# A change to a kernel

A Trainium2 kernel in raw Bass. Each change is traced through the code before it is run; then its result is given, and at the end why.

## The inputs

From the reference program:

~~~python
kernel_name = 'mk_vit_tower_postln_d2_tok_img256_r4_44db8b'
~~~

The reference program's inputs, by name, type and shape:

~~~text
x: float32 [32, 64, 64, 2]
L0_tok_t: float32 [64]
L0_tok_mean_t: float32 [32, 64, 2]
L0_tok_gamma_t: float32 [32, 64, 1]
L0_attn_W_in: float32 [256, 64]
L0_attn_W_xproj: float32 [48, 128]
L0_attn_W_dt: float32 [128, 16]
L0_attn_b_dt: float32 [128]
L0_attn_A_log_f: float32 [128, 16]
L0_attn_A_log_b: float32 [128, 16]
L0_attn_D_f: float32 [128]
L0_attn_D_b: float32 [128]
L0_attn_W_global: float32 [256, 256]
L0_attn_b_global: float32 [256]
L0_attn_W_gate: float32 [256, 256]
L0_attn_b_gate: float32 [256]
L0_attn_W_out: float32 [64, 256]
L0_ffn_route_id: int32 [64]
L0_ffn_Wi: float32 [128, 64]
L0_ffn_bi: float32 [128]
L0_ffn_Wr: float32 [2, 16, 128, 128]
L0_ffn_br: float32 [2, 16, 128]
L0_ffn_Ws: float32 [2, 1, 128, 128]
L0_ffn_bs: float32 [2, 1, 128]
L0_ffn_Wo: float32 [64, 128]
L0_ffn_bo: float32 [64]
L1_attn_Wq: float32 [64, 64]
L1_attn_Wk: float32 [64, 64]
L1_attn_Wv: float32 [64, 64]
L1_ffn_gate_w: float32 [64, 16]
L1_ffn_gate_b: float32 [16]
L1_ffn_w1: float32 [16, 64, 128]
L1_ffn_b1: float32 [16, 128]
L1_ffn_w2: float32 [16, 128, 64]
L1_ffn_b2: float32 [16, 64]
L1_ffn_gamma: float32 [64]
L1_ffn_beta: float32 [64]
~~~

## The kernel

This version passes the check below. Parts that the changes do not touch are left out, as marked.

~~~python
from contextlib import ExitStack
import math
import numpy as np
import concourse.bass as bass
from concourse import mybir
F32 = mybir.dt.float32
F32R = mybir.dt.float32r
BF16 = mybir.dt.bfloat16
I32 = mybir.dt.int32
U32 = mybir.dt.uint32
ALU = mybir.AluOpType
ACT = mybir.ActivationFunctionType
AX_X = mybir.AxisListType.X
P = 128
B, L, D = 32, 64, 64
TOK = B * L
TILES = TOK // P
BANK = 512
CHUNKS = TOK // BANK
C = 32
FEAT = 4
DI, NS, DR = 128, 16, 16
HALF = TOK // 2
HB = B // 2
NL, E, HID = 2, 16, 128
GROUPS = 64
GT = TOK // GROUPS
EPS = 1e-5
LN_ROW = 2.0 ** -10
LN_SCALE = LN_ROW ** 2
LN_CLAMP = 2.0 ** 70
LN_OVERFLOW = 2.0 ** 128 * LN_SCALE
OBS_W, SA, SC = 1500.0, 20.0, 90.0
CENTERS = ((5.0, 6.0), (-5.0, -6.0))
LOG_2PI = float(np.log(2.0 * np.pi))
def bass_vit_tower(nc, t, out):
    ctx = ExitStack()
    with ctx:
        sems = {}
        def sem(name):
            if name not in sems:
                sems[name] = ctx.enter_context(nc.semaphore(name))
            return sems[name]
        def sb(name, shape, dt=F32):
            return ctx.enter_context(nc.sbuf_tensor(name, shape, dt))
        ident = sb("ident", [P, P])
        cvec = sb("cvec", [P, 5])
        tmask = sb("tmask", [P, 16])
        gam = sb("gam", [P, 4, C])
        mx = sb("mx", [P, 4, C])
        my = sb("my", [P, 4, C])
# ... lines 52 to 84 left out
        tiny = sb("tiny", [P, 128 + 8])
        coefs = sb("coefs", [P, 2, 4 * C])
        stats = sb("stats", [P, 4, TILES])
        finite = sb("finite", [P, TILES])
        h = sb("h", [P, TILES, D])
        centered = sb("centered", [P, TILES, D])
        with nc.sbuf_tensor("featT", [P, 2, 4, P], F32R) as featT:
            pass
        squares = sb("squares", [P, TILES, D])
        arena = sb("arena", [P, 21 * 1024 + 256])
        K = 1024
        def view(at, shape, parts=P):
            n = int(np.prod(shape))
            v = arena[0:parts, at:at + n]
            if len(shape) == 2:
                v = v.rearrange("p (a b) -> p a b", a=shape[0])
            if len(shape) == 3:
                v = v.rearrange("p (a b c) -> p a b c", a=shape[0], b=shape[1])
            return v
        xin = view(0, [TILES, L, 2])
        feat = view(2 * K, [2, D, FEAT])
        parts = view(2 * K + 512, [2, 4, 2 * D])
        shifted = view(4 * K, [2, 32, C])
        logmax = view(6 * K, [TILES, D])
        expsum = view(7 * K, [TILES, D])
        obstacle = view(8 * K, [TILES, D])
        dx2 = view(9 * K, [2, 2, 2 * D])
        dy2 = view(9 * K + 512, [2, 2, 2 * D])
        below = view(10 * K, [2, 2, 2 * D])
        soft = view(10 * K + 512, [2, 2, 2 * D])
        V = view(14 * K, [TILES, D])
        xysq = centered[:].rearrange("p t d -> p (t d)")[:, 0:4 * D].rearrange("p (j t k) -> p j t k", j=2, k=2)
        table = view(15 * K, [NL, E, HID])
        VT = view(15 * K, [TOK], D)
# ... lines 119 to 156 left out
        with nc.sbuf_tensor("blockdiag", [P, 2, 4, 16, C], F32R) as blockdiag:
            pass
        with nc.sbuf_tensor("scanbufs", [P, 4, HALF], F32) as scanbufs:
# ... lines 160 to 163 left out
        with nc.sbuf_tensor("wsel", [HID, NL, GROUPS, HID], F32) as wsel:
# ... lines 165 to 168 left out
        ps = ctx.enter_context(nc.psum_tensor("ps", [P, 8, BANK], F32))
        def banks(a, b, parts=P):
            return ps[0:parts, a:b, :].rearrange("p b n -> p (b n)")
        def rows(bank):
            return banks(bank, bank + 2).rearrange("p (t d) -> p t d", d=D)
        block = ctx.enter_context(nc.Block())
        @block.sync
        def _(sp):
            def load(dst, name, group):
                sp.dma_start(dst, t[name]).then_inc(sem(group), 16)
            load(xin, "x", "x_loaded")
            load(gam[:], "gam", "coef_loaded")
            load(mx[:], "mx", "coef_loaded")
            load(my[:], "my", "coef_loaded")
            load(cvec[:], "cvec", "coef_loaded")
            load(tmask[:], "tmask", "coef_loaded")
            load(ident[:], "ident", "ident_loaded")
# ... lines 186 to 217 left out
            load(iota16[:], "iota16", "moe_loaded")
            sp.wait_ge(sem("routes_loaded"), 16)
            sp.wait_ge(sem("table_ready"), NL)
            with sp.register("route") as reg:
                with sp.Fori(0, GROUPS) as g:
# ... lines 223 to 227 left out
            sp.wait_ge(sem("y_done"), 4)
            load(w1[0:D], "w1", "moe_loaded")
            load(w1[D:P], "w1", "moe_loaded")
            sp.wait_ge(sem("final_ready"), 1)
            sp.dma_start(out.rearrange("(t p) d -> p t d", p=P), h[:]).then_inc(sem("stored"), 16)
            sp.wait_ge(sem("stored"), 16)
        @block.gpsimd
        def _(pool):
            step = [0]
            def link(ins):
                step[0] += 1
                ins.then_inc(sem("pool_step"), 1)
                pool.wait_ge(sem("pool_step"), step[0])
            pool.memset(feat[:, :, :, 3:4], 1.0).then_inc(sem("feat_const"), 1)
            pool.wait_ge(sem("x_loaded"), 16)
            pool.wait_ge(sem("feat_const"), 1)
            with pool.Fori(0, TILES // 2) as i:
                def build(j):
                    src = xin[:, bass.ds(i * 2 + j, 1), :, :].rearrange("p a t k -> p (a t) k")
                    pool.tensor_tensor(xysq[:, j], src, src, ALU.mult).then_inc(sem("pool_squared"), 1)
                    pool.wait_ge(sem("pool_squared"), i * 2 + j + 1)
                    pool.tensor_tensor(feat[:, j, :, 0:1], xysq[:, j, :, 0:1], xysq[:, j, :, 1:2],
                                       ALU.add).then_inc(sem("feat_built"), 1)
                    pool.tensor_copy(feat[:, j, :, 1:3], src).then_inc(sem("feat_built"), 1)
                def low(j):
                    pool.wait_ge(sem("high_ready"), i * 2 + j + 1)
                    pool.tensor_tensor(parts[:, j, :, D:2 * D], feat[:, j].rearrange("p t f -> p (t f)")
                                       .rearrange("p (q r) -> p q r", q=4), parts[:, j, :, 0:D],
                                       ALU.subtract).then_inc(sem("low_ready"), 1)
                    pool.wait_ge(sem("low_ready"), i * 2 + j + 1)
                build(0)
                build(1)
                low(0)
                low(1)
                w = dx2[:, 0].rearrange("p k n -> p (k n)")
                dd = dy2[:, 0].rearrange("p k n -> p (k n)")
                bl = below[:, 0].rearrange("p k n -> p (k n)")
                sf = soft[:, 0].rearrange("p k n -> p (k n)")
                pool.wait_ge(sem("obs_squared"), i * 4 + 4)
                pool.nop(nofuse=True)
                pool.tensor_scalar(w, w, SA, None, ALU.mult).then_inc(sem("obs_step"), 1)
                pool.wait_ge(sem("obs_step"), i * 3 + 1)
                pool.tensor_tensor(dd, w, dd, ALU.add).then_inc(sem("obs_d"), 1)
                pool.wait_ge(sem("obs_d"), i + 1)
                pool.nop(nofuse=True)
                pool.tensor_scalar(bl, dd, -SC, 0.0, ALU.add, ALU.min).then_inc(sem("obs_step"), 1)
                pool.wait_ge(sem("obs_step"), i * 3 + 2)
                pool.wait_ge(sem("obs_ln"), i + 1)
                pool.tensor_tensor(sf, sf, bl, ALU.subtract).then_inc(sem("obs_step"), 1)
                pool.wait_ge(sem("obs_step"), i * 3 + 3)
                pool.tensor_tensor(obstacle[:, bass.ds(i * 2, 2), :].rearrange("p a t -> p (a t)"), soft[:, 0, 0, :],
                                   soft[:, 0, 1, :], ALU.add).then_inc(sem("obs_done"), 1)
                pool.wait_ge(sem("obs_done"), i + 1)
            pool.wait_ge(sem("mamba_loaded"), 7 * 16)
            pool.tensor_copy(sel[:], sel32[:].unsqueeze(2).broadcast_to([96, 32, P])).then_inc(sem("sel_ready"), 1)
            for half in range(2):
                with pool.Fori(0, NS // 2) as n2:
                    for j in range(2):
                        pool.wait_ge(sem("B_copied"), n2 * 2 + (half * NS + j + 1))
                        for d in range(2):
                            pool.wait_ge(sem(f"scanned{d}"), n2 * 2 + (half * NS + j + 1))
                        pool.tensor_tensor(dBu[j], Bcopy[j], du[:, half * HALF:(half + 1) * HALF], ALU.mult)\
                            .then_inc(sem("dBu_ready"), 1)
# ... lines 291 to 301 left out
        def _(act):
            def layernorm_part(n):
                act.wait_ge(sem("centered"), n)
                act.activation(squares[:], squares[:] if n == 1 else centered[:], ACT.Square, scale=LN_ROW)\
                   .then_inc(sem("squared"), 1)
                act.wait_ge(sem("varsum"), n)
                act.activation(stats[:, 3, :], stats[:, 2, :], ACT.Sqrt, bias=cvec[:, 4:5],
                               scale=1.0 / D).then_inc(sem("rooted"), 1)
            act.preload_act_table_set("natural_log_exp_and_others")
            act.wait_ge(sem("coef_loaded"), 5 * 16)
            act.activation(tiny[:, 0:4 * C], gam[:].rearrange("p a b -> p (a b)"), ACT.Ln)\
               .then_inc(sem("lng_ready"), 1)
            act.wait_ge(sem("coefs_ready"), 1)
            act.activation(coefs[:, 1, :].bitcast(F32R), coefs[:, 0, :], ACT.Copy).then_inc(sem("coefs_high"), 1)
            act.wait_ge(sem("x_loaded"), 16)
            act.wait_ge(sem("centers_ready"), 1)
            with act.Fori(0, TILES // 2) as i:
                for k in range(2):
                    for a, dst in enumerate((dx2, dy2)):
                        at = 128 + 2 * k + a
                        act.activation(dst[:, 0, k, :].rearrange("p (a t) -> p a t", a=2),
                                       xin[:, bass.ds(i * 2, 2), :, a], ACT.Square,
                                       bias=tiny[:, at:at + 1]).then_inc(sem("obs_squared"), 1)
                for j in range(2):
                    act.wait_ge(sem("feat_built"), (i * 2 + j) * 2 + 2)
                    act.wait_ge(sem("parts_free"), i * 2 + j + 1)
                    act.activation(parts[:, j, :, 0:D].bitcast(F32R), feat[:, j].rearrange("p t f -> p (t f)")
                                   .rearrange("p (q r) -> p q r", q=4), ACT.Copy).then_inc(sem("high_ready"), 1)
                for j in range(2):
                    act.wait_ge(sem("feat_turned"), i * 2 + j + 1)
                    act.wait_ge(sem("featT_free"), i * 2 + j + 1)
                    act.activation(featT[:, j], ps[:, 4 + j, :].rearrange("p (a n) -> p a n", a=4),
                                   ACT.Copy).then_inc(sem("featT_ready"), 1)
                    for g in range(2):
                        act.wait_ge(sem("shifted"), (i * 2 + j) * 2 + (g + 1 + 2))
                        act.activation(shifted[:, g], shifted[:, g], ACT.Exp).then_inc(sem("exp_ready"), 1)
                    if j == 0:
                        sf = soft[:, 0].rearrange("p k n -> p (k n)")
                        act.wait_ge(sem("obs_d"), i + 1)
                        act.activation(sf, dy2[:, 0].rearrange("p k n -> p (k n)"), ACT.Abs, bias=tiny[:, 132:133])\
                           .then_inc(sem("obs_e"), 1)
                        act.wait_ge(sem("obs_e"), i * 2 + 1)
                        act.activation(sf, sf, ACT.Exp, scale=-1.0).then_inc(sem("obs_e"), 1)
                        act.wait_ge(sem("obs_e"), i * 2 + 2)
                        act.activation(sf, sf, ACT.Ln, bias=1.0).then_inc(sem("obs_ln"), 1)
                act.wait_ge(sem("obs_done"), i + 1)
            act.wait_ge(sem("expsum_ready"), 2 * TILES)
            act.activation(expsum, expsum, ACT.Ln).then_inc(sem("lnsum_ready"), 1)
            act.wait_ge(sem("V_turned"), 1)
            act.wait_ge(sem("routed_loaded"), NL * GROUPS * 16)
            act.activation(VT[:, 0:HALF], banks(4, 6, D), ACT.Copy).then_inc(sem("VT_a"), 1)
            act.wait_ge(sem("mamba_loaded"), 7 * 16)
            act.activation(Aneg[:], Aneg[:], ACT.Exp).then_inc(sem("A_exp"), 1)
            for c in range(CHUNKS):
                act.wait_ge(sem("xz_done"), c + 1)
# ... lines 357 to 366 left out
            act.wait_ge(sem("sp_abs"), 1)
            act.activation(spa, spa, ACT.Exp, scale=-1.0).then_inc(sem("sp_e"), 1)
            act.wait_ge(sem("sp_e"), 1)
            act.activation(spa, spa, ACT.Ln, bias=1.0).then_inc(sem("sp_ln"), 1)
            act.wait_ge(sem("A_ready"), 1)
            act.wait_ge(sem("du_ready"), 1)
            act.wait_ge(sem("scanned0"), 2)
            act.wait_ge(sem("scanned1"), 2)
            for half in range(2):
                dl = delta[:, half * HALF:(half + 1) * HALF].rearrange("p (b l) -> p b l", l=L)
                with act.Fori(0, NS // 2) as n2:
                    for j in range(2):
                        k = half * NS + j
                        act.wait_ge(sem("Bn_ready"), n2 * 2 + (k + 1))
                        act.wait_ge(sem("dBu_ready"), n2 * 2 + (k + 1))
                        act.activation(Bcopy[j], banks(0, 2), ACT.Copy).then_inc(sem("B_copied"), 1)
                        for d in range(2):
                            act.wait_ge(sem(f"scanned{d}"), n2 * 2 + (k + 2))
# ... lines 385 to 443 left out
        def _(pe):
            def turn_rows(src, name):
                for i in range(TILES):
                    mm = pe.transpose(ps[0:D, 4 + i // 4, (i % 4) * P:(i % 4) * P + P], src[:, i, :], ident[:])
                mm.then_inc(sem(name), 1)
            pe.wait_ge(sem("ident_loaded"), 16)
            pe.nop().then_inc(sem("parts_free"), 2)
            pe.nop().then_inc(sem("featT_free"), 2)
            pe.nop().then_inc(sem("shifted"), 2)
            pe.wait_ge(sem("blockdiag_ready"), 2)
            with pe.Fori(0, TILES // 2) as i:
                for j in range(2):
                    pe.wait_ge(sem("low_ready"), i * 2 + j + 1)
                    for q in range(4):
                        mm = pe.transpose(ps[:, 4 + j, q * P:(q + 1) * P], parts[:, j, q, :], ident[:])
                    mm.then_inc(sem("feat_turned"), 1)
                    pe.wait_ge(sem("feat_turned"), i * 2 + j + 1)
                    pe.nop().then_inc(sem("parts_free"), 1)
                for j in range(2):
                    pe.wait_ge(sem("featT_ready"), i * 2 + j + 1)
                    for g in range(2):
                        pe.wait_ge(sem("shifted"), (i * 2 + j) * 2 + g + 1)
                        for b in range(2):
                            for part in range(2):
                                mm = pe.matmul(ps[:, 2 * g + b, :], featT[:, j, 2 * g + b, :],
                                               blockdiag[:, part, 2 * g + b].rearrange("p a c -> p (a c)"),
                                               start=(part == 0), stop=(part == 1))
                        mm.then_inc(sem("lp_done"), 1)
                    pe.wait_ge(sem("lp_done"), (i * 2 + j) * 2 + 2)
                    pe.nop().then_inc(sem("featT_free"), 1)
# ... lines 474 to 494 left out
            def spread(row, half, bank, name):
                for q in range(2):
                    mm = pe.matmul(ps[:, bank + q, :], sel[:, row, :],
                                   planes[:, half * HALF + q * BANK:half * HALF + (q + 1) * BANK],
                                   start=True, stop=True)
                mm.then_inc(sem(name), 1)
            def accumulate(d):
                for q in range(2):
                    mm = pe.matmul(ps[:, 4 + 2 * d + q, :], ident[:], hC[d][:, q * BANK:(q + 1) * BANK],
                                   start=False, stop=False, skip_group_check=True)
                mm.then_inc(sem(f"y_added{d}"), 1)
# ... lines 506 to 512 left out
            for half in range(2):
# ... lines 514 to 522 left out
                if half:
                    pe.wait_ge(sem("B_copied"), k)
                spread(0, half, 0, "Bn_ready")
                if half:
                    pe.wait_ge(sem("hC_ready1"), k)
                spread(NS, half, 2, "Cn_ready")
                with pe.Fori(0, NS - 1) as n:
                    pe.wait_ge(sem("B_copied"), n + k + 1)
                    spread(bass.ds(n + 1, 1), half, 0, "Bn_ready")
                    pe.wait_ge(sem("hC_ready0"), n + k + 1)
                    pe.wait_ge(sem("hC_ready1"), n + k + 1)
                    spread(bass.ds(n + NS + 1, 1), half, 2, "Cn_ready")
                    accumulate(0)
                    accumulate(1)
                pe.wait_ge(sem("hC_ready0"), k + NS)
                accumulate(0)
                pe.wait_ge(sem("hC_ready1"), k + NS)
                accumulate(1)
# ... lines 541 to 630 left out
                def first(e):
                    pe.wait_ge(sem("z_free"), c * E + e + 1)
                    for part in range(2):
                        mm = pe.matmul(ps[:, e % 4, :], w1s[:, part, e, :], xs[:, bass.ds(c * BANK, BANK)],
                                       start=(part == 0), stop=(part == 1))
                    mm.then_inc(sem("z_done"), 1)
                def second(e):
                    pe.wait_ge(sem("hr_ready"), c * E + e + 1)
                    pe.nop().then_inc(sem("z_free"), 1)
                    if e % 2 == 0:
                        pe.wait_ge(sem("pair_free"), c * (E // 2) + (e // 2 + 1))
                    for q in range(4):
                        at = (e % 2) * 256 + q * D
                        mm = pe.matmul(ps[:, 4 + (e // 2) % 2, at:at + D], hr[:, e % 4, q * P:(q + 1) * P],
                                       w2[:, e, :], start=True, stop=True)
                    mm.then_inc(sem("eo_done"), 1)
# ... lines 647 to 653 left out
        def _(dve):
            step = [0]
            def link(ins):
                step[0] += 1
                ins.then_inc(sem("dve_step"), 1)
                dve.wait_ge(sem("dve_step"), step[0])
            def event(ins, name, n):
                ins.then_inc(sem(name), 1)
                dve.wait_ge(sem(name), n)
            def over_rows(x):
                return x.unsqueeze(2).broadcast_to([P, TILES, D])
            def over_tiles(x):
                return x.unsqueeze(1).broadcast_to([P, TILES, D])
# ... lines 667 to 690 left out
            for k, cc in enumerate((-CENTERS[0][0], -CENTERS[0][1], -CENTERS[1][0], -CENTERS[1][1], -SC)):
                link(dve.memset(tiny[:, 128 + k:129 + k], cc))
            dve.memset(stats[:, 3, 0:1], 0.0).then_inc(sem("centers_ready"), 1)
            dve.wait_ge(sem("coef_loaded"), 5 * 16)
            fl = lambda x: x.rearrange("p a b -> p (a b)")
            G, MX, MY = fl(gam[:]), fl(mx[:]), fl(my[:])
            W = coefs[:, 0, :]
            T1, T2 = (fl(squares[:])[:, k * 128:(k + 1) * 128] for k in range(2))
            link(dve.tensor_scalar(W, MX, cvec[:, 1:2], cvec[:, 0:1], ALU.mult, ALU.add))
            link(dve.scalar_tensor_tensor(W, MY, cvec[:, 2:3], W, ALU.mult, ALU.add))
            link(dve.tensor_tensor(T1, MX, MX, ALU.mult))
            link(dve.tensor_tensor(T2, MY, MY, ALU.mult))
            link(dve.tensor_tensor(T1, T1, T2, ALU.add))
            link(dve.scalar_tensor_tensor(W, T1, cvec[:, 3:4], W, ALU.mult, ALU.add))
            link(dve.tensor_tensor(T1, G, G, ALU.mult))
            link(dve.reciprocal(T2, T1))
            link(dve.tensor_tensor(W, W, T2, ALU.mult))
            dve.wait_ge(sem("lng_ready"), 1)
            link(dve.tensor_scalar(T1, tiny[:, 0:4 * C], 4.0, 2.0 * LOG_2PI, ALU.mult, ALU.add))
            event(dve.scalar_tensor_tensor(W, T1, cvec[:, 3:4], W, ALU.mult, ALU.add), "coefs_ready", 1)
            dve.wait_ge(sem("coefs_high"), 1)
            link(dve.tensor_tensor(W, W, coefs[:, 1, :], ALU.subtract))
            for part in range(2):
                src = coefs[:, 1 - part, :].rearrange("p (q c) -> p q c", q=4)
                for q in range(4):
# ... lines 716 to 722 left out
            with dve.Fori(0, TILES // 2) as i:
                def shift(j, g):
                    n = j * 2 + g
                    src = banks(2 * g, 2 * g + 2).rearrange("p (t c) -> p t c", c=C)
                    m = logmax[:, bass.ds(i * 2 + j, 1), g * 32:g * 32 + 32].rearrange("p a t -> p (a t)")
                    dve.wait_ge(sem("lp_done"), i * 4 + n + 1)
                    dve.tensor_reduce(m, src, AX_X, ALU.max).then_inc(sem("max_ready"), 1)
                    dve.wait_ge(sem("max_ready"), i * 4 + (n + 1))
                    dve.tensor_tensor(shifted[:, g], src, m.unsqueeze(2).broadcast_to([P, 32, C]),
                                      ALU.subtract).then_inc(sem("shifted"), 1)
                def total(j, g):
                    dve.wait_ge(sem("exp_ready"), i * 4 + j * 2 + g + 1)
                    s = expsum[:, bass.ds(i * 2 + j, 1), g * 32:g * 32 + 32].rearrange("p a t -> p (a t)")
                    dve.tensor_reduce(s, shifted[:, g], AX_X, ALU.add).then_inc(sem("expsum_ready"), 1)
                    dve.wait_ge(sem("expsum_ready"), i * 4 + j * 2 + g + 1)
                shift(0, 0)
                shift(0, 1)
                total(0, 0)
                shift(1, 0)
                total(0, 1)
                shift(1, 1)
                total(1, 0)
                total(1, 1)
            dve.wait_ge(sem("obs_done"), TILES // 2)
            dve.wait_ge(sem("lnsum_ready"), 1)
            link(dve.tensor_tensor(logmax, logmax, expsum, ALU.add))
            link(dve.tensor_scalar(logmax, logmax, -math.log(C), None, ALU.add))
            event(dve.scalar_tensor_tensor(V, obstacle, OBS_W, logmax, ALU.mult, ALU.add), "V_ready", 1)
            dve.wait_ge(sem("V_turned"), 1)
            dve.wait_ge(sem("routed_loaded"), NL * GROUPS * 16)
            dve.tensor_copy(VT[:, HALF:TOK], banks(6, 8, D)).then_inc(sem("VT_b"), 1)
            dve.wait_ge(sem("A_exp"), 1)
# ... lines 755 to 786 left out
                        dve.wait_ge(sem("Cn_ready"), n2 * 2 + (at + 1))
# ... lines 788 to 791 left out
                        dve.wait_ge(sem("hC_ready0"), n2 * 2 + (at + 1))
                        dve.wait_ge(sem("hC_ready1"), n2 * 2 + (at + 1))
# ... lines 794 to 892 left out
def kernel(**inputs):
# ... lines 894 to 898 left out
    def by_feature(x):
        x = np.repeat(x.T.reshape(4, 16, 1, C), FEAT, axis=2).reshape(4, D, C).transpose(1, 0, 2)
        return c(np.concatenate([x, x], 0))
    def everywhere(x, parts=P):
        return c(np.broadcast_to(x, (parts, x.size)))
    f = np.arange(P) % FEAT
    cvec = np.zeros((P, 5), np.float32)
    cvec[f == 0, 0] = -0.5
    cvec[f == 1, 1] = 1.0
    cvec[f == 2, 2] = 1.0
    cvec[f == 3, 3] = -0.5
    cvec[:, 4] = EPS * LN_SCALE
    tmask = ((np.arange(P) // FEAT) % 16)[:, None] == np.arange(16)
    m, n = np.arange(P)[:, None] % L, np.arange(L)[None, :]
    arrays = {
        "x": c(a["x"].reshape(TILES, P, L, 2).transpose(1, 0, 2, 3)),
        "gam": by_feature(a["L0_tok_gamma_t"][:, :, 0]),
        "mx": by_feature(a["L0_tok_mean_t"][:, :, 0]),
        "my": by_feature(a["L0_tok_mean_t"][:, :, 1]),
# ... lines 918 to 927 left out
        "sel32": np.tile(np.eye(32, dtype=np.float32), (3, 1)),
# ... lines 929 to 956 left out
    tensors = {k: nc.dram_tensor(f"in_{k}", x.shape, _mybir.dt.from_np(x.dtype), kind="ExternalInput").ap()
               for k, x in arrays.items()}
    out = nc.dram_tensor("out_h", (TOK, D), _mybir.dt.float32, kind="ExternalOutput").ap()
# ... lines 960 to 963 left out
~~~

## The check

Each version is built for the chip and then run in the instruction-level simulator with its race detector on. The run must end, and the outputs must be finite and agree with the reference within bounds. A version can fail by a data race, a semaphore race, a deadlock, NaN or inf, wrong values, a read of memory that it has not written, or a refusal by the build. The simulator fills memory that was never written with NaN and refuses most reads of bytes that still belong to an earlier tile. The race detector takes semaphore waits and drains, with what follows from them, as order. Queue order serves between TensorE's matmuls and transposes, except in the row-tile case below; on another engine it does not order a compute instruction's write after an earlier compute instruction's read, whatever the distance. It also counts as data races, when nothing orders them, two engines on one PSUM bank and 32-partition quadrant, reads included; two matmuls from different row tiles of one tiling mode into one bank and quadrant; and two Pool instructions in which different Q7 cores both read or both write the same 16 partitions, the cores being counted from each operand's start partition. A wait on an engine's compute instruction covers its earlier compute instructions. Most reads of SBUF or PSUM bytes last written under another tensor's name are refused, padding included.

## Change 1, to the kernel above

~~~diff
--- before.py
+++ after.py
@@ -18,13 +18,18 @@
 BANK = 512
 CHUNKS = TOK // BANK
 C = 32
-FEAT = 4
+GROUP_T = 16
+TG = D // GROUP_T
+ROUND = 2 * P
+ROUNDS = TOK // ROUND
 DI, NS, DR = 128, 16, 16
 HALF = TOK // 2
 HB = B // 2
 NL, E, HID = 2, 16, 128
 GROUPS = 64
 GT = TOK // GROUPS
+COEF_LOADS = 6
+PICKS = GROUPS // (ROUNDS - 2)
 EPS = 1e-5
 LN_ROW = 2.0 ** -10
 LN_SCALE = LN_ROW ** 2
@@ -44,11 +49,13 @@
         def sb(name, shape, dt=F32):
             return ctx.enter_context(nc.sbuf_tensor(name, shape, dt))
         ident = sb("ident", [P, P])
-        cvec = sb("cvec", [P, 5])
+        cvec = sb("cvec", [P, 3])
         tmask = sb("tmask", [P, 16])
-        gam = sb("gam", [P, 4, C])
-        mx = sb("mx", [P, 4, C])
-        my = sb("my", [P, 4, C])
+        gam = sb("gam", [P, TG, C])
+        mean = sb("mean", [P, TG, C])
+        gam_t = sb("gam_t", [D, C])
+        mean_t = sb("mean_t", [D, 2, C])
+        ones3 = sb("ones3", [3, P], BF16)
         WinT = sb("WinT", [D, 2 * DI])
         WxT = sb("WxT", [DI, 48])
         WdtT = sb("WdtT", [DR, DI])
@@ -86,10 +93,10 @@
         coefs = sb("coefs", [P, 2, 4 * C])
         stats = sb("stats", [P, 4, TILES])
         finite = sb("finite", [P, TILES])
+        with nc.sbuf_tensor("features", [P, 2, TG, ROUND], F32R) as features:
+            pass
         h = sb("h", [P, TILES, D])
         centered = sb("centered", [P, TILES, D])
-        with nc.sbuf_tensor("featT", [P, 2, 4, P], F32R) as featT:
-            pass
         squares = sb("squares", [P, TILES, D])
         arena = sb("arena", [P, 21 * 1024 + 256])
         K = 1024
@@ -102,8 +109,7 @@
                 v = v.rearrange("p (a b c) -> p a b c", a=shape[0], b=shape[1])
             return v
         xin = view(0, [TILES, L, 2])
-        feat = view(2 * K, [2, D, FEAT])
-        parts = view(2 * K + 512, [2, 4, 2 * D])
+        points = view(2 * K, [2, TG, ROUND])
         shifted = view(4 * K, [2, 32, C])
         logmax = view(6 * K, [TILES, D])
         expsum = view(7 * K, [TILES, D])
@@ -113,7 +119,9 @@
         below = view(10 * K, [2, 2, 2 * D])
         soft = view(10 * K + 512, [2, 2, 2 * D])
         V = view(14 * K, [TILES, D])
-        xysq = centered[:].rearrange("p t d -> p (t d)")[:, 0:4 * D].rearrange("p (j t k) -> p j t k", j=2, k=2)
+        const_t = view(11 * K, [4, C], D)
+        const_parts = view(11 * K + 128, [3, C // 2], D).bitcast(BF16)
+        const_rows = view(12 * K, [TG, BANK // 2], 3).bitcast(BF16)
         table = view(15 * K, [NL, E, HID])
         VT = view(15 * K, [TOK], D)
         u = view(0, [TOK])
@@ -178,10 +186,13 @@
                 sp.dma_start(dst, t[name]).then_inc(sem(group), 16)
             load(xin, "x", "x_loaded")
             load(gam[:], "gam", "coef_loaded")
-            load(mx[:], "mx", "coef_loaded")
-            load(my[:], "my", "coef_loaded")
+            load(mean[:], "mean", "coef_loaded")
+            load(gam_t[:], "gam_t", "coef_loaded")
+            load(mean_t[:], "mean_t", "coef_loaded")
             load(cvec[:], "cvec", "coef_loaded")
             load(tmask[:], "tmask", "coef_loaded")
+            for j in range(2):
+                sp.dma_start(points[:, j], t["points"][j]).then_inc(sem("points_loaded"), 16)
             load(ident[:], "ident", "ident_loaded")
             load(routes[:], "routes", "routes_loaded")
             load(WinT[:], "WinT", "mamba_loaded")
@@ -219,12 +230,21 @@
             sp.wait_ge(sem("routes_loaded"), 16)
             sp.wait_ge(sem("table_ready"), NL)
             with sp.register("route") as reg:
-                with sp.Fori(0, GROUPS) as g:
+                def pick(g):
                     sp.reg_load(reg, routes[0:1, bass.ds(g, 1)])
                     e = sp.snap(reg, min_val=0, max_val=E - 1)
                     for l in range(NL):
                         sp.dma_start(wsel[:, l, bass.ds(g, 1), :], table[:, l, bass.ds(e, 1), :])\
                           .then_inc(sem("routed_loaded"), 16)
+                with sp.Fori(0, ROUNDS // 2 - 1) as i:
+                    for j in range(2):
+                        sp.wait_ge(sem("low_ready"), (i * 2 + j) * 2 + 2)
+                        sp.dma_start(points[:, j], t["points"][bass.ds(i * 2 + (j + 2), 1)]
+                                     .rearrange("a p q n -> (a p) q n")).then_inc(sem("points_loaded"), 16)
+                        with sp.Fori(0, PICKS) as g:
+                            pick(i * (2 * PICKS) + g + j * PICKS)
+                for g in range((ROUNDS - 2) * PICKS, GROUPS):
+                    pick(g)
             sp.wait_ge(sem("y_done"), 4)
             load(w1[0:D], "w1", "moe_loaded")
             load(w1[D:P], "w1", "moe_loaded")
@@ -238,46 +258,36 @@
                 step[0] += 1
                 ins.then_inc(sem("pool_step"), 1)
                 pool.wait_ge(sem("pool_step"), step[0])
-            pool.memset(feat[:, :, :, 3:4], 1.0).then_inc(sem("feat_const"), 1)
-            pool.wait_ge(sem("x_loaded"), 16)
-            pool.wait_ge(sem("feat_const"), 1)
-            with pool.Fori(0, TILES // 2) as i:
-                def build(j):
-                    src = xin[:, bass.ds(i * 2 + j, 1), :, :].rearrange("p a t k -> p (a t) k")
-                    pool.tensor_tensor(xysq[:, j], src, src, ALU.mult).then_inc(sem("pool_squared"), 1)
-                    pool.wait_ge(sem("pool_squared"), i * 2 + j + 1)
-                    pool.tensor_tensor(feat[:, j, :, 0:1], xysq[:, j, :, 0:1], xysq[:, j, :, 1:2],
-                                       ALU.add).then_inc(sem("feat_built"), 1)
-                    pool.tensor_copy(feat[:, j, :, 1:3], src).then_inc(sem("feat_built"), 1)
-                def low(j):
-                    pool.wait_ge(sem("high_ready"), i * 2 + j + 1)
-                    pool.tensor_tensor(parts[:, j, :, D:2 * D], feat[:, j].rearrange("p t f -> p (t f)")
-                                       .rearrange("p (q r) -> p q r", q=4), parts[:, j, :, 0:D],
-                                       ALU.subtract).then_inc(sem("low_ready"), 1)
-                    pool.wait_ge(sem("low_ready"), i * 2 + j + 1)
-                build(0)
-                build(1)
-                low(0)
-                low(1)
-                w = dx2[:, 0].rearrange("p k n -> p (k n)")
-                dd = dy2[:, 0].rearrange("p k n -> p (k n)")
-                bl = below[:, 0].rearrange("p k n -> p (k n)")
-                sf = soft[:, 0].rearrange("p k n -> p (k n)")
-                pool.wait_ge(sem("obs_squared"), i * 4 + 4)
+            def low(n, j):
+                pool.wait_ge(sem("high_ready"), n + 1)
+                for at in (32, 96):
+                    s = slice(at, at + 32)
+                    pool.tensor_tensor(features[s, j], points[s, j], features[s, j].bitcast(F32), ALU.subtract)\
+                        .then_inc(sem("low_ready"), 1)
+            def obstacle_part(n):
+                w, dd, bl, sf = (x[:, 0].rearrange("p k n -> p (k n)") for x in (dx2, dy2, below, soft))
+                pool.wait_ge(sem("obs_squared"), n * 4 + 4)
                 pool.nop(nofuse=True)
                 pool.tensor_scalar(w, w, SA, None, ALU.mult).then_inc(sem("obs_step"), 1)
-                pool.wait_ge(sem("obs_step"), i * 3 + 1)
+                pool.wait_ge(sem("obs_step"), n * 3 + 1)
                 pool.tensor_tensor(dd, w, dd, ALU.add).then_inc(sem("obs_d"), 1)
-                pool.wait_ge(sem("obs_d"), i + 1)
+                pool.wait_ge(sem("obs_d"), n + 1)
                 pool.nop(nofuse=True)
                 pool.tensor_scalar(bl, dd, -SC, 0.0, ALU.add, ALU.min).then_inc(sem("obs_step"), 1)
-                pool.wait_ge(sem("obs_step"), i * 3 + 2)
-                pool.wait_ge(sem("obs_ln"), i + 1)
+                pool.wait_ge(sem("obs_step"), n * 3 + 2)
+                pool.wait_ge(sem("obs_ln"), n + 1)
                 pool.tensor_tensor(sf, sf, bl, ALU.subtract).then_inc(sem("obs_step"), 1)
-                pool.wait_ge(sem("obs_step"), i * 3 + 3)
-                pool.tensor_tensor(obstacle[:, bass.ds(i * 2, 2), :].rearrange("p a t -> p (a t)"), soft[:, 0, 0, :],
+                pool.wait_ge(sem("obs_step"), n * 3 + 3)
+                pool.tensor_tensor(obstacle[:, bass.ds(n * 2, 2), :].rearrange("p a t -> p (a t)"), soft[:, 0, 0, :],
                                    soft[:, 0, 1, :], ALU.add).then_inc(sem("obs_done"), 1)
-                pool.wait_ge(sem("obs_done"), i + 1)
+            low(0, 0)
+            low(1, 1)
+            with pool.Fori(0, ROUNDS // 2 - 1) as i:
+                for j in range(2):
+                    obstacle_part(i * 2 + j)
+                    low(i * 2 + (j + 2), j)
+            for n in range(ROUNDS - 2, ROUNDS):
+                obstacle_part(n)
             pool.wait_ge(sem("mamba_loaded"), 7 * 16)
             pool.tensor_copy(sel[:], sel32[:].unsqueeze(2).broadcast_to([96, 32, P])).then_inc(sem("sel_ready"), 1)
             for half in range(2):
@@ -305,46 +315,57 @@
                 act.activation(squares[:], squares[:] if n == 1 else centered[:], ACT.Square, scale=LN_ROW)\
                    .then_inc(sem("squared"), 1)
                 act.wait_ge(sem("varsum"), n)
-                act.activation(stats[:, 3, :], stats[:, 2, :], ACT.Sqrt, bias=cvec[:, 4:5],
+                act.activation(stats[:, 3, :], stats[:, 2, :], ACT.Sqrt, bias=cvec[:, 2:3],
                                scale=1.0 / D).then_inc(sem("rooted"), 1)
             act.preload_act_table_set("natural_log_exp_and_others")
-            act.wait_ge(sem("coef_loaded"), 5 * 16)
-            act.activation(tiny[:, 0:4 * C], gam[:].rearrange("p a b -> p (a b)"), ACT.Ln)\
-               .then_inc(sem("lng_ready"), 1)
+            act.wait_ge(sem("coef_loaded"), COEF_LOADS * 16)
+            act.activation(const_t[:, 3, :], gam_t[:], ACT.Ln).then_inc(sem("lng_ready"), 1)
             act.wait_ge(sem("coefs_ready"), 1)
             act.activation(coefs[:, 1, :].bitcast(F32R), coefs[:, 0, :], ACT.Copy).then_inc(sem("coefs_high"), 1)
-            act.wait_ge(sem("x_loaded"), 16)
-            act.wait_ge(sem("centers_ready"), 1)
-            with act.Fori(0, TILES // 2) as i:
+            act.wait_ge(sem("const_ready"), 3)
+            for k in range(3):
+                act.dma_start(const_rows[k:k + 1].rearrange("a q (t c) -> (a q t) c", c=C), const_parts[:, k, :])\
+                   .then_inc(sem("const_moved"), 16)
+            def high(n, j):
+                act.wait_ge(sem("points_loaded"), n * 16 + 16)
+                act.activation(points[D:P, j], points[D:P, j], ACT.Square).then_inc(sem("points_squared"), 1)
+                act.wait_ge(sem("points_squared"), n + 1)
+                act.activation(features[:, j], points[:, j], ACT.Copy).then_inc(sem("high_ready"), 1)
+            def exponentials(n, more):
+                def exp(j, g):
+                    act.wait_ge(sem("shifted"), n * 4 + (2 * j + g + 1 + 2))
+                    act.activation(shifted[:, g], shifted[:, g], ACT.Exp).then_inc(sem("exp_ready"), 1)
+                exp(0, 0)
                 for k in range(2):
                     for a, dst in enumerate((dx2, dy2)):
                         at = 128 + 2 * k + a
                         act.activation(dst[:, 0, k, :].rearrange("p (a t) -> p a t", a=2),
-                                       xin[:, bass.ds(i * 2, 2), :, a], ACT.Square,
+                                       xin[:, bass.ds(n * 2, 2), :, a], ACT.Square,
                                        bias=tiny[:, at:at + 1]).then_inc(sem("obs_squared"), 1)
+                exp(0, 1)
+                exp(1, 0)
+                sf = soft[:, 0].rearrange("p k n -> p (k n)")
+                act.wait_ge(sem("obs_d"), n + 1)
+                act.activation(sf, dy2[:, 0].rearrange("p k n -> p (k n)"), ACT.Abs, bias=tiny[:, 132:133])\
+                   .then_inc(sem("obs_e"), 1)
+                act.wait_ge(sem("obs_e"), n * 2 + 1)
+                act.activation(sf, sf, ACT.Exp, scale=-1.0).then_inc(sem("obs_e"), 1)
+                act.wait_ge(sem("obs_e"), n * 2 + 2)
+                act.activation(sf, sf, ACT.Ln, bias=1.0).then_inc(sem("obs_ln"), 1)
+                exp(1, 1)
+                if more is not None:
+                    act.wait_ge(sem("lp_done"), n * 4 + 4)
+                    high(n + 2, more)
+                act.wait_ge(sem("obs_done"), n + 1)
+            act.wait_ge(sem("x_loaded"), 16)
+            act.wait_ge(sem("centers_ready"), 1)
+            high(0, 0)
+            high(1, 1)
+            with act.Fori(0, ROUNDS // 2 - 1) as i:
                 for j in range(2):
-                    act.wait_ge(sem("feat_built"), (i * 2 + j) * 2 + 2)
-                    act.wait_ge(sem("parts_free"), i * 2 + j + 1)
-                    act.activation(parts[:, j, :, 0:D].bitcast(F32R), feat[:, j].rearrange("p t f -> p (t f)")
-                                   .rearrange("p (q r) -> p q r", q=4), ACT.Copy).then_inc(sem("high_ready"), 1)
-                for j in range(2):
-                    act.wait_ge(sem("feat_turned"), i * 2 + j + 1)
-                    act.wait_ge(sem("featT_free"), i * 2 + j + 1)
-                    act.activation(featT[:, j], ps[:, 4 + j, :].rearrange("p (a n) -> p a n", a=4),
-                                   ACT.Copy).then_inc(sem("featT_ready"), 1)
-                    for g in range(2):
-                        act.wait_ge(sem("shifted"), (i * 2 + j) * 2 + (g + 1 + 2))
-                        act.activation(shifted[:, g], shifted[:, g], ACT.Exp).then_inc(sem("exp_ready"), 1)
-                    if j == 0:
-                        sf = soft[:, 0].rearrange("p k n -> p (k n)")
-                        act.wait_ge(sem("obs_d"), i + 1)
-                        act.activation(sf, dy2[:, 0].rearrange("p k n -> p (k n)"), ACT.Abs, bias=tiny[:, 132:133])\
-                           .then_inc(sem("obs_e"), 1)
-                        act.wait_ge(sem("obs_e"), i * 2 + 1)
-                        act.activation(sf, sf, ACT.Exp, scale=-1.0).then_inc(sem("obs_e"), 1)
-                        act.wait_ge(sem("obs_e"), i * 2 + 2)
-                        act.activation(sf, sf, ACT.Ln, bias=1.0).then_inc(sem("obs_ln"), 1)
-                act.wait_ge(sem("obs_done"), i + 1)
+                    exponentials(i * 2 + j, j)
+            for n in range(ROUNDS - 2, ROUNDS):
+                exponentials(n, None)
             act.wait_ge(sem("expsum_ready"), 2 * TILES)
             act.activation(expsum, expsum, ACT.Ln).then_inc(sem("lnsum_ready"), 1)
             act.wait_ge(sem("V_turned"), 1)
@@ -372,6 +393,7 @@
             act.wait_ge(sem("du_ready"), 1)
             act.wait_ge(sem("scanned0"), 2)
             act.wait_ge(sem("scanned1"), 2)
+            act.preload_act_table_set("exp_and_others")
             for half in range(2):
                 dl = delta[:, half * HALF:(half + 1) * HALF].rearrange("p (b l) -> p b l", l=L)
                 with act.Fori(0, NS // 2) as n2:
@@ -447,30 +469,22 @@
                     mm = pe.transpose(ps[0:D, 4 + i // 4, (i % 4) * P:(i % 4) * P + P], src[:, i, :], ident[:])
                 mm.then_inc(sem(name), 1)
             pe.wait_ge(sem("ident_loaded"), 16)
-            pe.nop().then_inc(sem("parts_free"), 2)
-            pe.nop().then_inc(sem("featT_free"), 2)
             pe.nop().then_inc(sem("shifted"), 2)
             pe.wait_ge(sem("blockdiag_ready"), 2)
-            with pe.Fori(0, TILES // 2) as i:
+            pe.wait_ge(sem("const_moved"), 3 * 16)
+            with pe.Fori(0, ROUNDS // 2) as i:
                 for j in range(2):
-                    pe.wait_ge(sem("low_ready"), i * 2 + j + 1)
-                    for q in range(4):
-                        mm = pe.transpose(ps[:, 4 + j, q * P:(q + 1) * P], parts[:, j, q, :], ident[:])
-                    mm.then_inc(sem("feat_turned"), 1)
-                    pe.wait_ge(sem("feat_turned"), i * 2 + j + 1)
-                    pe.nop().then_inc(sem("parts_free"), 1)
-                for j in range(2):
-                    pe.wait_ge(sem("featT_ready"), i * 2 + j + 1)
-                    for g in range(2):
-                        pe.wait_ge(sem("shifted"), (i * 2 + j) * 2 + g + 1)
-                        for b in range(2):
-                            for part in range(2):
-                                mm = pe.matmul(ps[:, 2 * g + b, :], featT[:, j, 2 * g + b, :],
-                                               blockdiag[:, part, 2 * g + b].rearrange("p a c -> p (a c)"),
-                                               start=(part == 0), stop=(part == 1))
-                        mm.then_inc(sem("lp_done"), 1)
-                    pe.wait_ge(sem("lp_done"), (i * 2 + j) * 2 + 2)
-                    pe.nop().then_inc(sem("featT_free"), 1)
+                    pe.wait_ge(sem("low_ready"), (i * 2 + j) * 2 + 2)
+                    for tile in range(2):
+                        for g in range(2):
+                            pe.wait_ge(sem("shifted"), (i * 2 + j) * 4 + (tile * 2 + g + 1))
+                            for b in range(2 * g, 2 * g + 2):
+                                for part in range(2):
+                                    pe.matmul(ps[:, b, :], features[:, j, b, tile * P:(tile + 1) * P],
+                                              blockdiag[:, part, b].rearrange("p a c -> p (a c)"),
+                                              start=(part == 0), stop=False)
+                                mm = pe.matmul(ps[:, b, :], ones3[:], const_rows[:, b, :], start=False, stop=True)
+                            mm.then_inc(sem("lp_done"), 1)
             pe.wait_ge(sem("V_ready"), 1)
             turn_rows(V, "V_turned")
             pe.wait_ge(sem("mamba_loaded"), 7 * 16)
@@ -526,18 +540,22 @@
                 if half:
                     pe.wait_ge(sem("hC_ready1"), k)
                 spread(NS, half, 2, "Cn_ready")
-                with pe.Fori(0, NS - 1) as n:
-                    pe.wait_ge(sem("B_copied"), n + k + 1)
-                    spread(bass.ds(n + 1, 1), half, 0, "Bn_ready")
-                    pe.wait_ge(sem("hC_ready0"), n + k + 1)
-                    pe.wait_ge(sem("hC_ready1"), n + k + 1)
-                    spread(bass.ds(n + NS + 1, 1), half, 2, "Cn_ready")
+                pe.wait_ge(sem("B_copied"), k + 1)
+                spread(1, half, 0, "Bn_ready")
+                def state(n, more):
+                    pe.wait_ge(sem("hC_ready0"), n + (k + 1))
+                    pe.wait_ge(sem("hC_ready1"), n + (k + 1))
+                    if more > 0:
+                        spread(bass.ds(n + (NS + 1), 1), half, 2, "Cn_ready")
+                    if more > 1:
+                        pe.wait_ge(sem("B_copied"), n + (k + 2))
+                        spread(bass.ds(n + 2, 1), half, 0, "Bn_ready")
                     accumulate(0)
                     accumulate(1)
-                pe.wait_ge(sem("hC_ready0"), k + NS)
-                accumulate(0)
-                pe.wait_ge(sem("hC_ready1"), k + NS)
-                accumulate(1)
+                with pe.Fori(0, NS - 2) as n:
+                    state(n, 2)
+                state(NS - 2, 1)
+                state(NS - 1, 0)
             pe.wait_ge(sem("gate_loaded"), 5 * 16)
             pe.wait_ge(sem("ymean_ready"), 1)
             for a in range(2):
@@ -691,28 +709,35 @@
             for k, cc in enumerate((-CENTERS[0][0], -CENTERS[0][1], -CENTERS[1][0], -CENTERS[1][1], -SC)):
                 link(dve.memset(tiny[:, 128 + k:129 + k], cc))
             dve.memset(stats[:, 3, 0:1], 0.0).then_inc(sem("centers_ready"), 1)
-            dve.wait_ge(sem("coef_loaded"), 5 * 16)
+            dve.wait_ge(sem("coef_loaded"), COEF_LOADS * 16)
             fl = lambda x: x.rearrange("p a b -> p (a b)")
-            G, MX, MY = fl(gam[:]), fl(mx[:]), fl(my[:])
+            G, M = fl(gam[:]), fl(mean[:])
             W = coefs[:, 0, :]
             T1, T2 = (fl(squares[:])[:, k * 128:(k + 1) * 128] for k in range(2))
-            link(dve.tensor_scalar(W, MX, cvec[:, 1:2], cvec[:, 0:1], ALU.mult, ALU.add))
-            link(dve.scalar_tensor_tensor(W, MY, cvec[:, 2:3], W, ALU.mult, ALU.add))
-            link(dve.tensor_tensor(T1, MX, MX, ALU.mult))
-            link(dve.tensor_tensor(T2, MY, MY, ALU.mult))
-            link(dve.tensor_tensor(T1, T1, T2, ALU.add))
-            link(dve.scalar_tensor_tensor(W, T1, cvec[:, 3:4], W, ALU.mult, ALU.add))
             link(dve.tensor_tensor(T1, G, G, ALU.mult))
             link(dve.reciprocal(T2, T1))
-            link(dve.tensor_tensor(W, W, T2, ALU.mult))
+            link(dve.tensor_scalar(W, M, cvec[:, 1:2], cvec[:, 0:1], ALU.mult, ALU.add))
+            event(dve.tensor_tensor(W, W, T2, ALU.mult), "coefs_ready", 1)
+            a, b, c = (const_t[:, k, :] for k in range(3))
+            link(dve.tensor_tensor(a, mean_t[:, 0, :], mean_t[:, 0, :], ALU.mult))
+            link(dve.tensor_tensor(b, mean_t[:, 1, :], mean_t[:, 1, :], ALU.mult))
+            link(dve.tensor_tensor(a, a, b, ALU.add))
+            link(dve.tensor_tensor(b, gam_t[:], gam_t[:], ALU.mult))
+            link(dve.reciprocal(c, b))
+            link(dve.tensor_tensor(a, a, c, ALU.mult))
             dve.wait_ge(sem("lng_ready"), 1)
-            link(dve.tensor_scalar(T1, tiny[:, 0:4 * C], 4.0, 2.0 * LOG_2PI, ALU.mult, ALU.add))
-            event(dve.scalar_tensor_tensor(W, T1, cvec[:, 3:4], W, ALU.mult, ALU.add), "coefs_ready", 1)
+            link(dve.tensor_scalar(b, const_t[:, 3, :], -2.0, -LOG_2PI, ALU.mult, ALU.add))
+            link(dve.scalar_tensor_tensor(a, a, -0.5, b, ALU.mult, ALU.add))
+            for k in range(3):
+                event(dve.tensor_copy(const_parts[:, k, :], a), "const_ready", k + 1)
+                if k < 2:
+                    link(dve.tensor_tensor(a, a, const_parts[:, k, :], ALU.subtract))
+            link(dve.memset(ones3[:], 1.0))
             dve.wait_ge(sem("coefs_high"), 1)
             link(dve.tensor_tensor(W, W, coefs[:, 1, :], ALU.subtract))
             for part in range(2):
-                src = coefs[:, 1 - part, :].rearrange("p (q c) -> p q c", q=4)
-                for q in range(4):
+                src = coefs[:, 1 - part, :].rearrange("p (q c) -> p q c", q=TG)
+                for q in range(TG):
                     ins = dve.tensor_tensor(blockdiag[:, part, q], src[:, q].unsqueeze(1).broadcast_to([P, 16, C]),
                                             tmask[:].unsqueeze(2).broadcast_to([P, 16, C]), ALU.mult)
                 ins.then_inc(sem("blockdiag_ready"), 1)
@@ -720,29 +745,33 @@
             for l in range(NL):
                 dve.tensor_tensor(table[:, l], table[:, l], WsT[:, l, :].unsqueeze(1).broadcast_to([HID, E, HID]),
                                   ALU.add).then_inc(sem("table_ready"), 1)
-            with dve.Fori(0, TILES // 2) as i:
-                def shift(j, g):
-                    n = j * 2 + g
-                    src = banks(2 * g, 2 * g + 2).rearrange("p (t c) -> p t c", c=C)
-                    m = logmax[:, bass.ds(i * 2 + j, 1), g * 32:g * 32 + 32].rearrange("p a t -> p (a t)")
-                    dve.wait_ge(sem("lp_done"), i * 4 + n + 1)
-                    dve.tensor_reduce(m, src, AX_X, ALU.max).then_inc(sem("max_ready"), 1)
-                    dve.wait_ge(sem("max_ready"), i * 4 + (n + 1))
-                    dve.tensor_tensor(shifted[:, g], src, m.unsqueeze(2).broadcast_to([P, 32, C]),
-                                      ALU.subtract).then_inc(sem("shifted"), 1)
-                def total(j, g):
-                    dve.wait_ge(sem("exp_ready"), i * 4 + j * 2 + g + 1)
-                    s = expsum[:, bass.ds(i * 2 + j, 1), g * 32:g * 32 + 32].rearrange("p a t -> p (a t)")
-                    dve.tensor_reduce(s, shifted[:, g], AX_X, ALU.add).then_inc(sem("expsum_ready"), 1)
-                    dve.wait_ge(sem("expsum_ready"), i * 4 + j * 2 + g + 1)
-                shift(0, 0)
-                shift(0, 1)
-                total(0, 0)
-                shift(1, 0)
-                total(0, 1)
-                shift(1, 1)
-                total(1, 0)
-                total(1, 1)
+            def shift(n, j, g):
+                src = banks(2 * g, 2 * g + 2).rearrange("p (t c) -> p t c", c=C)
+                m = logmax[:, bass.ds(n * 2 + j, 1), g * 32:g * 32 + 32].rearrange("p a t -> p (a t)")
+                dve.wait_ge(sem("lp_done"), n * 4 + (j * 2 + g + 1))
+                dve.tensor_reduce(m, src, AX_X, ALU.max).then_inc(sem("max_ready"), 1)
+                dve.wait_ge(sem("max_ready"), n * 4 + (j * 2 + g + 1))
+                dve.tensor_tensor(shifted[:, g], src, m.unsqueeze(2).broadcast_to([P, 32, C]),
+                                  ALU.subtract).then_inc(sem("shifted"), 1)
+            def total(n, j, g):
+                dve.wait_ge(sem("exp_ready"), n * 4 + (j * 2 + g + 1))
+                s = expsum[:, bass.ds(n * 2 + j, 1), g * 32:g * 32 + 32].rearrange("p a t -> p (a t)")
+                dve.tensor_reduce(s, shifted[:, g], AX_X, ALU.add).then_inc(sem("expsum_ready"), 1)
+                dve.wait_ge(sem("expsum_ready"), n * 4 + (j * 2 + g + 1))
+            def costs(n, first):
+                shift(n, 0, 0)
+                if not first:
+                    total(n - 1, 1, 1)
+                shift(n, 0, 1)
+                total(n, 0, 0)
+                shift(n, 1, 0)
+                total(n, 0, 1)
+                shift(n, 1, 1)
+                total(n, 1, 0)
+            costs(0, True)
+            with dve.Fori(1, ROUNDS) as n:
+                costs(n, False)
+            total(ROUNDS - 1, 1, 1)
             dve.wait_ge(sem("obs_done"), TILES // 2)
             dve.wait_ge(sem("lnsum_ready"), 1)
             link(dve.tensor_tensor(logmax, logmax, expsum, ALU.add))
@@ -897,24 +926,25 @@
     a = {k: np.asarray(x) for k, x in inputs.items()}
     c = np.ascontiguousarray
     def by_feature(x):
-        x = np.repeat(x.T.reshape(4, 16, 1, C), FEAT, axis=2).reshape(4, D, C).transpose(1, 0, 2)
-        return c(np.concatenate([x, x], 0))
+        x = x.transpose(1, 2, 0).reshape(TG, 2 * GROUP_T, C).transpose(1, 0, 2)
+        return c(np.tile(x, (4, 1, 1)))
     def everywhere(x, parts=P):
         return c(np.broadcast_to(x, (parts, x.size)))
-    f = np.arange(P) % FEAT
-    cvec = np.zeros((P, 5), np.float32)
-    cvec[f == 0, 0] = -0.5
-    cvec[f == 1, 1] = 1.0
-    cvec[f == 2, 2] = 1.0
-    cvec[f == 3, 3] = -0.5
-    cvec[:, 4] = EPS * LN_SCALE
-    tmask = ((np.arange(P) // FEAT) % 16)[:, None] == np.arange(16)
+    row = np.arange(P)
+    cvec = np.zeros((P, 3), np.float32)
+    cvec[row >= D, 0] = -0.5
+    cvec[row < D, 1] = 1.0
+    cvec[:, 2] = EPS * LN_SCALE
+    tmask = ((row % 32) // 2)[:, None] == np.arange(GROUP_T)
+    points = a["x"].reshape(ROUNDS, ROUND, TG, 2 * GROUP_T).transpose(0, 3, 2, 1)
     m, n = np.arange(P)[:, None] % L, np.arange(L)[None, :]
     arrays = {
         "x": c(a["x"].reshape(TILES, P, L, 2).transpose(1, 0, 2, 3)),
-        "gam": by_feature(a["L0_tok_gamma_t"][:, :, 0]),
-        "mx": by_feature(a["L0_tok_mean_t"][:, :, 0]),
-        "my": by_feature(a["L0_tok_mean_t"][:, :, 1]),
+        "points": c(np.tile(points, (1, 4, 1, 1))),
+        "gam": by_feature(np.broadcast_to(a["L0_tok_gamma_t"], (C, D, 2))),
+        "mean": by_feature(a["L0_tok_mean_t"]),
+        "gam_t": c(a["L0_tok_gamma_t"][:, :, 0].T),
+        "mean_t": c(a["L0_tok_mean_t"].transpose(1, 2, 0)),
         "cvec": cvec,
         "tmask": tmask.astype(np.float32),
         "ident": np.eye(P, dtype=np.float32),
~~~

### Trace

1. The hunks in order:
- Constants: FEAT goes; TG=4, ROUND=256, ROUNDS=8, COEF_LOADS=6 and PICKS=64//6=10 arrive.
- Tensors: `cvec` [P,3], `gam`/`mean`, `gam_t`, `mean_t`, `ones3`; `features` replaces `featT`.
- Views: `points`, `const_t`, `const_parts`, `const_rows`; `feat`, `parts` and `xysq` go.
- Sync: new loads, two first `points` loads, then reloads among the picks (`points_loaded`, `low_ready`).
- Pool: `build` goes; `low` works on partitions 32 and 96; `obstacle_part`.
- Act: constants, three DMAs on `const_moved`, `high`, `exponentials`, a table preload.
- PE: direct matmuls into banks 0 to 3 with a third constant term; the state loop is re-ordered.
- DVE: new coefficients, three bf16 constant parts, `costs`.
- Host: new arrays.

2. Space and aliasing. `features` takes 2*4*256*4 = 8192 bytes per partition and is released at once. `h` and `centered` follow at 16*64*4 = 4096 each, so they lie over it. `squares` no longer overlaps the feature tensor. The printed early code writes neither `h` nor `centered`, and `features` is written by Act before PE reads it. `points` is 2*4*256 = 2048 words, from 2K to 4K, ending where `shifted` begins. `const_t` (128 words) and `const_parts` (48 words) fit in 11K, and `const_rows` fills 12K to 13K. No overlap arises among these.

3. Coefficients. Six loads feed `coef_loaded`: gam, mean, gam_t, mean_t, cvec, tmask. Waits for `COEF_LOADS * 16` = 96 take the full total. W is mean/gamma² on rows below 64 and -0.5/gamma² above. The constant is -0.5*mean²/gamma² - 2 ln gamma - LOG_2PI. The old one was -0.5*(4 ln gamma + 2 LOG_2PI) plus the mean term, so the values agree. `tmask` uses `(row % 32) // 2`, matching points laid out as 16 t by 2 coordinates and tiled four times.

4. Constant transport. DVE splits `a` into three bf16 parts with `event(..., "const_ready", k + 1)`, and Act waits for 3 before the DMAs. PE waits `const_moved` 48, which is the full sum. `ones3` is memset before the blockdiag instructions, whose increments PE awaits. The destination `const_rows[k:k + 1].rearrange("a q (t c) -> (a q t) c", c=C)` folds a one-partition dim into 64 blocks of 32 elements. The Trainium skill says an SBUF-side pattern takes its partition from dim 0; whether the builder keeps a one-count partition dim here is not shown. That stays a risk, not a finding.

5. First `points` trips. Sync runs `for j in range(2): sp.dma_start(points[:, j], t["points"][j]).then_inc(sem("points_loaded"), 16)`, with no wait between the two. Act runs `high(0, 0)`: `act.wait_ge(sem("points_loaded"), n * 16 + 16)`, thus 16 for n=0, then squares `points[D:P, 0]`. Can the second DMA's increments satisfy that 16? The DMA page of the Trainium skill says completion is not FIFO per issuing engine, and that two DMAs in flight on one semaphore can let such a wait pass before the earlier one has landed. Both loads are in flight; nothing makes the second wait for the first. A mixture of their engine increments can supply 16 while load 0 is unfinished. Act would then read and write `points[:, 0]` against a DMA still writing it. The suspicion stands: the wait for 16 has two possible sources.

6. Middle and last reloads. Sync waits `low_ready` for n*2+2, so 2 before load 2 and 4 before load 3. `low(1, 1)` can finish before load 2 lands, since Pool needs only `high_ready` 2. Loads 2 and 3 may then also overlap, while Act waits 48 for n=2. The last loads, 6 and 7, follow the same form; the final value 128 is unambiguous. Slot reuse itself is sound: `low_ready` n*2+2 covers Pool's reads, and Pool's `high_ready` covers Act's.

7. Pool ordering. `low(1, 1)` works from partitions 32 and 96, and the wait that used to follow on `low_ready` is removed. The next instruction, in `obstacle_part(0)`, waits `obs_squared` 4. Act sends that after `exp(0, 0)`, which needs `shifted` 3, which needs `lp_done` 1; PE then needs only `low_ready` 2, from n=0. So `low(1, 1)` is unordered with the 128-partition `tensor_scalar`. With cores counted from the operand start, partitions 32 to 47 belong to core 0 in the one and core 2 in the other. The check counts two such reads or writes as a data race. Likewise the `obs_done` add is no longer awaited before `low(n + 2)`. This is a second likely fault, reached after the first `high`.

8. PE and PSUM counts. Round n, tile, g waits `shifted` n*4+tile*2+g+1: 1 and 2 come from the initial nop, then 3 from DVE's first shift. Act's `exp` waits n*4+2j+g+3, the matching DVE result. `shift` waits `lp_done` n*4+j*2+g+1. For n=7 the last is 32, equal to 8 rounds of four. Banks 0,1 and 2,3 alternate, with DVE's reads awaited before PE rewrites them. The three matmuls per bank start with `start=True`, and the last stops.

9. `costs`: `shift(n,0,0)` follows `total(n-1,1,0)`, and `shift(n,0,1)` follows `total(n-1,1,1)`, so `shifted[:, g]` is not overwritten before its sum. Act's `high(n + 2)` waits `lp_done` n*4+4, which frees `features[:, j]`. The chain of reload, high, low and PE advances by rounds with no cycle visible.

10. Picks: i = 0..2, j, g give i*20+j*10+g = 0..59, then 60..63, so `routed_loaded` receives 128 increments of 16 as awaited. The state loop has n = 0..13, spreading B row n+2 up to 15 and C row n+17 up to 30; `state(14, 1)` spreads C row 31. Its B waits, n+k+2, match the old numbering shifted by one.

11. Ranking. The first fault met is `points_loaded` at 16: two unordered 16-increments are in flight before Act's first `high`, with no ordering line on any schedule. The Pool partition overlap comes later in the program. The forecast is a semaphore race; a data race on `points` or on Pool is the main alternative report.

Verdict before the run: it fails with a semaphore race (chance of passing: 5 in 100).

### Result

The version was refused by the build.

~~~text
AssertionError: Cannot rearrange SBTensorHandle or PSumTensorHandle across different partitions
  line 990, in kernel: bass_vit_tower(nc, tensors, out)
  line 311, in bass_vit_tower: @block.scalar
  line 327, in _: act.dma_start(const_rows[k:k + 1].rearrange("a q (t c) -> (a q t) c", c=C), const_parts[:, k, :])\
~~~

## Trying a fix

The build refuses the rearrange of `const_rows[k:k + 1]` that step 4 left as a risk. That slice is [1, 4, 512]; the pattern `(a q t) c` folds its partition dim `a` with `q` and `t` into 64 rows, so the result no longer steps one partition in dim 0. One count does not exempt it. A repair needs 64 source partitions to reach one destination partition with legal patterns on both sides: one [1, 32] copy per latent and part does, and 3 * 64 completions are then awaited. Two later faults are mended too. Per step 5, `points_loaded` has two loads in flight. Per step 7, Pool work starting at partition 32 or 96 is unordered with work starting at 0, so different cores share partitions.

~~~diff
--- before.py
+++ after.py
@@ -193,4 +193,6 @@
             load(tmask[:], "tmask", "coef_loaded")
             for j in range(2):
+                if j:
+                    sp.wait_ge(sem("points_loaded"), 16)
                 sp.dma_start(points[:, j], t["points"][j]).then_inc(sem("points_loaded"), 16)
             load(ident[:], "ident", "ident_loaded")
@@ -240,4 +242,5 @@
                     for j in range(2):
                         sp.wait_ge(sem("low_ready"), (i * 2 + j) * 2 + 2)
+                        sp.wait_ge(sem("points_loaded"), (i * 2 + j) * 16 + 32)
                         sp.dma_start(points[:, j], t["points"][bass.ds(i * 2 + (j + 2), 1)]
                                      .rearrange("a p q n -> (a p) q n")).then_inc(sem("points_loaded"), 16)
@@ -265,4 +268,5 @@
                     pool.tensor_tensor(features[s, j], points[s, j], features[s, j].bitcast(F32), ALU.subtract)\
                         .then_inc(sem("low_ready"), 1)
+                pool.wait_ge(sem("low_ready"), n * 2 + 2)
             def obstacle_part(n):
                 w, dd, bl, sf = (x[:, 0].rearrange("p k n -> p (k n)") for x in (dx2, dy2, below, soft))
@@ -281,4 +285,5 @@
                 pool.tensor_tensor(obstacle[:, bass.ds(n * 2, 2), :].rearrange("p a t -> p (a t)"), soft[:, 0, 0, :],
                                    soft[:, 0, 1, :], ALU.add).then_inc(sem("obs_done"), 1)
+                pool.wait_ge(sem("obs_done"), n + 1)
             low(0, 0)
             low(1, 1)
@@ -325,6 +330,8 @@
             act.wait_ge(sem("const_ready"), 3)
             for k in range(3):
-                act.dma_start(const_rows[k:k + 1].rearrange("a q (t c) -> (a q t) c", c=C), const_parts[:, k, :])\
-                   .then_inc(sem("const_moved"), 16)
+                for r in range(D):
+                    at = (r % GROUP_T) * C
+                    act.dma_start(const_rows[k:k + 1, r // GROUP_T, at:at + C], const_parts[r:r + 1, k, :])\
+                       .then_inc(sem("const_moved"), 16)
             def high(n, j):
                 act.wait_ge(sem("points_loaded"), n * 16 + 16)
@@ -472,5 +479,5 @@
             pe.nop().then_inc(sem("shifted"), 2)
             pe.wait_ge(sem("blockdiag_ready"), 2)
-            pe.wait_ge(sem("const_moved"), 3 * 16)
+            pe.wait_ge(sem("const_moved"), 3 * D * 16)
             with pe.Fori(0, ROUNDS // 2) as i:
                 for j in range(2):
~~~

Both sides of each constant copy are now [1, 32], and no rearrange touches the partition dim. Each points load starts only after all earlier ones have landed, so a wait on Act has one source. Pool waits separate the differing core maps and close no cycle. The new total is 3072 on `const_moved`. The main risks are the K=3 bf16 matmul joining an F32R group in one bank, and PE or DVE lines that the build had not reached. Chance of passing: 66 in 100.

The patched version passed the check.

The pass confirms that the refusal is gone. It proves neither the `points_loaded` waits nor the Pool waits singly, and the patched version was not run on a chip. The patch cures the refusal, at 64 copies per part, 192 in all. It gives up overlap between `points` loads: one semaphore per slot would do, at both load sites and in `high`.

## Why change 1 failed

The builder does not let a `rearrange` merge the partition dim of an `SBTensorHandle` or `PSumTensorHandle` with free dims, even at a count of one. The DMA page of the Trainium skill agrees with the idea: on the SBUF side the partition comes from dim 0 only, and later steps stay inside that partition's row.

Before the change no such copy existed: the constant was computed in `coefs`, on the feature rows that PE contracted.

On a chip. The build refuses this version, so no program exists and nothing reaches a chip.

The trace in hindsight. Step 4 went wrong. It quoted the deciding line, cited the dim 0 rule, and then left it as "a risk, not a finding" because the builder's handling of a one-count partition dim "is not shown". Step 11 then ranked by the order of the running program and dropped this line, though a refusal comes before any run. The forecast of a semaphore race was therefore wrong for this version.

The fault of step 5 stands by the code, though no run tested it alone: load 1's increments are ordered neither after Act's wait for 16 nor after the increments of load 0. In the patched version Sync waits for all earlier loads before it starts the next.

The Pool hazard of step 7 also stands by the code and was not tested alone. The patched version waits on `low_ready` at `n * 2 + 2` and on `obs_done` at `n + 1`, which orders those instructions.

To carry over. When a change rearranges an SBUF or PSUM tensor, check that the `rearrange` keeps the partition name alone as the first output dim, even when its count is one. Rank an operand form that the build may refuse ahead of run-time races, because the build meets it first.
